# Expert unit capacity reduced from 256 to 224 tokens, with the routed-expert path retiled to two tiles of 112 rows

A Trainium2 kernel in raw Bass, reviewed for correctness before it was run.

## The reference

~~~python
import numpy as np
import jax
import jax.numpy as jnp
def _softmax(x, axis=-1):
    return jax.nn.softmax(x, axis=axis)
def _gelu(x):
    return jax.nn.gelu(x, approximate=True)
def _silu(x):
    return jax.nn.silu(x)
def _sigmoid(x):
    return jax.nn.sigmoid(x)
def _layernorm(x, axis=-1, eps=1e-05):
    m = jnp.mean(x, axis=axis, keepdims=True)
    v = jnp.var(x, axis=axis, keepdims=True)
    return (x - m) / jnp.sqrt(v + eps)
def _scatter_add(tgt, idx, src, axis=0):
    return tgt.at[idx].add(src)
def _segment_sum(src, seg, n):
    return jax.ops.segment_sum(src, seg, n)
kernel_name = 'mk_flamingo_gated_d1_seqx_r4_d6f9ee'
def setup_inputs(seed: int=0):
    np.random.seed(seed)
    _w = jnp.asarray
    def _rec_inputs():
        import jax
        import jax.numpy as jnp
        _rk = jax.random.key(seed)
        x = 7.22e-05 + 1 * jax.random.normal(jax.random.fold_in(_rk, 1), (16, 100, 512), jnp.float32)
        _lenS = 100 - jax.random.randint(jax.random.fold_in(_rk, 7), (16,), 0, max(1, 100 // 4) + 1, jnp.int32)
        _lenS2 = 361 - jax.random.randint(jax.random.fold_in(_rk, 8), (16,), 0, max(1, 361 // 4) + 1, jnp.int32)
        _ctx_512P = jax.random.normal(jax.random.fold_in(_rk, 11), (16, 16, 128), jnp.float32)
        _ctx_512c = jax.random.dirichlet(jax.random.fold_in(_rk, 511), 0.3 * jnp.ones((16,), jnp.float32), (16, 361))
        _ctx_512t = jnp.einsum('bsk,bkd->bsd', _ctx_512c, _ctx_512P)
        _ctx_512t = _ctx_512t * jax.lax.rsqrt(jnp.mean(jnp.square(_ctx_512t)) + 1e-12) * 0.953939
        ctx_512 = -0.000514642 + 1.00011 * (_ctx_512t + 0.3 * jax.random.normal(jax.random.fold_in(_rk, 611), (16, 361, 128), jnp.float32))
        _g = jax.random.normal(jax.random.fold_in(_rk, 9001), (2, 1), jnp.float32)
        _g = jnp.sign(_g) * jnp.maximum(jnp.abs(_g), 1.0) + (_g == 0) * 1.0
        g_xattn = _g[0]
        g_ffn = _g[1]
        return (x, ctx_512, g_xattn, g_ffn)
    x, ctx_512, g_xattn, g_ffn = _rec_inputs()
    def _L0_xattn_setup():
        import jax, jax.numpy as jnp
        import numpy as np
        B, S, H, NH, L = (2, 512, 512, 16, 128)
        HD = H // NH
        key = jax.random.key(seed)
        k1, k2, k3, k4, k5 = jax.random.split(key, 5)
        scale = 0.02
        return {'q': jax.random.normal(k1, (B, S, H), dtype=jnp.float32), 'latent_kv': jax.random.normal(k2, (B, S, L), dtype=jnp.float32), 'Wq': jax.random.normal(k3, (H, H), dtype=jnp.float32) * scale, 'Wkv_expand': jax.random.normal(k4, (2 * H, L), dtype=jnp.float32) * scale, 'Wout': jax.random.normal(k5, (H, H), dtype=jnp.float32) * scale}
    _L0_xattn_all = _L0_xattn_setup()
    _L0_xattn_in = {k: v for k, v in _L0_xattn_all.items() if k in ('Wq', 'Wkv_expand', 'Wout')}
    del _L0_xattn_all
    def _L0_ffn_setup():
        import jax, jax.numpy as jnp
        import numpy as np
        H, I, E = (512, 1024, 8)
        B, S = (2, 512)
        key = jax.random.key(seed)
        ks = jax.random.split(key, 5)
        scale = 0.02
        return {'hidden_states': jax.random.normal(ks[0], (B, S, H), dtype=jnp.float32), 'router_w': jax.random.normal(ks[1], (H, E), dtype=jnp.float32) * scale, 'gate_w': jax.random.normal(ks[2], (E, H, I), dtype=jnp.float32) * scale, 'up_w': jax.random.normal(ks[3], (E, H, I), dtype=jnp.float32) * scale, 'down_w': jax.random.normal(ks[4], (E, I, H), dtype=jnp.float32) * scale}
    _L0_ffn_all = _L0_ffn_setup()
    _L0_ffn_in = {k: v for k, v in _L0_ffn_all.items() if k in ('router_w', 'gate_w', 'up_w', 'down_w')}
    del _L0_ffn_all
    return {'x': x, 'ctx_512': ctx_512, 'g_xattn': g_xattn, 'g_ffn': g_ffn, 'L0_xattn_Wq': _L0_xattn_in['Wq'], 'L0_xattn_Wkv_expand': _L0_xattn_in['Wkv_expand'], 'L0_xattn_Wout': _L0_xattn_in['Wout'], 'L0_ffn_router_w': _L0_ffn_in['router_w'], 'L0_ffn_gate_w': _L0_ffn_in['gate_w'], 'L0_ffn_up_w': _L0_ffn_in['up_w'], 'L0_ffn_down_w': _L0_ffn_in['down_w']}
def reference(x, ctx_512, g_xattn, g_ffn, L0_xattn_Wq, L0_xattn_Wkv_expand, L0_xattn_Wout, L0_ffn_router_w, L0_ffn_gate_w, L0_ffn_up_w, L0_ffn_down_w):
    import jax
    import jax.numpy as jnp
    def _L0_xattn_ref(q, latent_kv, Wq, Wkv_expand, Wout):
        import jax, jax.numpy as jnp
        import numpy as np
        B, S, H, NH, L = (2, 512, 512, 16, 128)
        HD = H // NH
        b, sq, _ = q.shape
        sk = latent_kv.shape[1]
        qp = q @ Wq.T
        kv = latent_kv @ Wkv_expand.T
        k, v = jnp.split(kv, 2, axis=-1)
        qh = qp.reshape(b, sq, NH, HD).transpose(0, 2, 1, 3)
        kh = k.reshape(b, sk, NH, HD).transpose(0, 2, 1, 3)
        vh = v.reshape(b, sk, NH, HD).transpose(0, 2, 1, 3)
        inv_sqrt_d = 1.0 / jnp.sqrt(jnp.float32(HD))
        scores = jnp.einsum('bhqd,bhkd->bhqk', qh, kh) * inv_sqrt_d
        causal = jnp.tril(jnp.ones((sq, sk), dtype=bool))
        scores = jnp.where(causal, scores, jnp.finfo(scores.dtype).min)
        attn = jax.nn.softmax(scores, axis=-1)
        out = jnp.einsum('bhqk,bhkd->bhqd', attn, vh)
        out = out.transpose(0, 2, 1, 3).reshape(b, sq, H)
        return out @ Wout.T
    def _L0_ffn_ref(hidden_states, router_w, gate_w, up_w, down_w):
        import jax, jax.numpy as jnp
        import numpy as np
        H, I, E = (512, 1024, 8)
        B, S = (2, 512)
        hidden_shape = hidden_states.shape
        x = hidden_states.reshape(-1, hidden_shape[-1])
        route = jax.nn.sigmoid(x @ router_w)
        max_ind = jnp.argmax(route, axis=1)
        max_prob = jnp.take_along_axis(route, max_ind[:, None], axis=1)
        out = jnp.zeros_like(x)
        num_experts = gate_w.shape[0]
        for e in range(num_experts):
            mask = (max_ind == e)[:, None]
            h = jax.nn.silu(x @ gate_w[e]) * (x @ up_w[e])
            out = out + jnp.where(mask, h @ down_w[e], 0.0)
        out = out * max_prob
        return out.reshape(hidden_shape)
    x = x + jnp.tanh(g_xattn[0]) * _L0_xattn_ref(_layernorm(x, axis=-1), ctx_512, L0_xattn_Wq, L0_xattn_Wkv_expand, L0_xattn_Wout)
    x = x + jnp.tanh(g_ffn[0]) * _L0_ffn_ref(_layernorm(x, axis=-1), L0_ffn_router_w, L0_ffn_gate_w, L0_ffn_up_w, L0_ffn_down_w)
    return x
_drawn_inputs = setup_inputs
def setup_inputs(seed=0):
    import zlib
    import numpy as np
    out = dict(_drawn_inputs(seed))
    spreads = {}
    factors = {'L0_xattn_Wq': 27.611}
    for name, (base, spread) in spreads.items():
        noise = np.random.default_rng([zlib.crc32(name.encode()), seed]).standard_normal(out[name].shape)
        drawn = base * np.exp(spread * noise) if base else spread * noise
        out[name] = jnp.asarray(drawn.astype(out[name].dtype))
    for name, factor in factors.items():
        out[name] = (out[name] * factor).astype(out[name].dtype)
    return out
~~~

## The kernel before

This version passed the check below.

Parts that the change does not touch are left out, as marked.

~~~python
from contextlib import ExitStack
import concourse.bass as bass
from concourse import mybir
F32 = mybir.dt.float32
F32R = mybir.dt.float32r
BF16 = mybir.dt.bfloat16
I32 = mybir.dt.int32
ALU = mybir.AluOpType
ACT = mybir.ActivationFunctionType
AX = mybir.AxisListType
P = 128
BANK = 512
EPS = 1e-5
MASKED = -3.0e38
OUT_OF_BOUNDS = 1 << 20
class Signal:
    def __init__(self, sem, per, credit=0):
        self.sem, self.per, self.credit = sem, per, credit
    def after(self, turn, count):
        return turn * self.per + (self.credit + count)
class Chain:
    def __init__(self, eng, sem, per):
        self.eng, self.sem, self.per = eng, sem, per
        self.turn, self.base, self.count = 0, 0, 0
    def begin(self, turn, base):
        self.turn, self.base, self.count = turn, base, 0
    def add(self, ins):
        ins.then_inc(self.sem, 1)
        self.count += 1
    def settle(self):
        if self.count:
            self.eng.wait_ge(self.sem, self.turn * self.per + (self.base + self.count))
    def link(self, ins):
        self.add(ins)
        self.settle()
def flamingo_block(nc, x, ctx, g_xattn, g_ffn, Wq, Wkv, Wout, router_w, gate_w, up_w, down_w, out):
    B, S, H = x.shape
    L = ctx.shape[2]
    E, _, I = gate_w.shape
    HD = 32
    NH = H // HD
    T = B * S
    KC = H // P
    CB = 4
    NCH = B // CB
    CT = CB * S
    HP = P // HD
    NT = CB * KC
    SCALE = HD ** -0.5
    CAP = 256
    TT = CAP // P
    BLOCKS = -(-T // CAP)
    SLOTS = BLOCKS * CAP
    MORE = E * (BLOCKS - 1)
    UNITS_MAX = E + (T - E) // CAP
    NJ = 4
    JW = I // NJ
    JC = JW // P
    DEEP = 3
    SOONER = 2
    SPARE_FROM = 14
    KEEP = HP + 2
    XW = H + 8
    assert L == P and H == KC * P and CB * S <= BANK and JW * KC == JC * H == 1024
    xf = x.rearrange("b s d -> (b s) d")
    x_chunk = x.rearrange("(c i) s d -> c s i d", i=CB)
    ctx_chunk = ctx[:, 0:S, :].rearrange("(c i) s d -> c s i d", i=CB)
    of = out.rearrange("b s d -> (b s) d")
    x1_rows = nc.dram_tensor("x1_rows", [T, XW], F32, kind="Internal").ap()
    x2_rows = nc.dram_tensor("x2_rows", [T, H], F32, kind="Internal").ap()
    token_table = nc.dram_tensor("token_table", [E * SLOTS, 1], I32, kind="Internal").ap()
    unit_table = nc.dram_tensor("unit_table", [UNITS_MAX, 2], I32, kind="Internal").ap()
    st = ExitStack()
    with st:
        def sb(name, shape, dt):
            return st.enter_context(nc.sbuf_tensor(name, shape, dt))
        def sem(name):
            return st.enter_context(nc.semaphore(name))
# ... lines 79 to 147 left out
        more_units = sb("more_units", [P, 1], I32)
        units = sb("units", [1, 2 * UNITS_MAX], I32)
        staging = sb("staging", [P, max(2 * 3 * 1024, KC * CB * HP * S)], F32)
        raw = staging[:, 0:2 * 3 * 1024].rearrange("p (s w n) -> p s w n", s=2, w=3)
        keys_b = staging[:, 0:KC * CB * HP * S].rearrange("p (m i j s) -> p m i j s", m=KC, i=CB, j=HP)
        gu_hi = sb("gu_hi", [P, 2, 2, KC, JW], F32R)
        gu_lo = sb("gu_lo", [P, 2, 2, KC, JW], F32R)
        idx_next = sb("idx_next", [P, TT], I32)
        idx_now = sb("idx_now", [P, TT], I32)
        slot_of = sb("slot_of", [P, TT, P], F32)
        tok_less = sb("tok_less", [P, CB], F32)
        idx_f = sb("idx_f", [P, TT], F32)
        dn_hi, dn_lo = (w[:].rearrange("p (s k) n -> p s k n", s=2) for w in (wq_hi, wq_lo))
        h_hi, h_lo = (w[:].rearrange("p (s k n) -> p s k n", s=2, k=JC) for w in (wkv_hi, wkv_lo))
        xg = x2
        x1g = x1
        rows = xn
        silu_g = qT[:, 2:4, 0:JC * CAP // 2]
        h_f = qT[:, 0:2, 0:JC * CAP // 2]
        wq_raw = raw[:, 0, 0:2, :].rearrange("p a b -> p (a b)").rearrange("p (o i) -> p o i", o=KC)
        wo_raw = x2[:]
        wkv_raw = raw[:, 0, 2, :].rearrange("p (r l) -> p r l", l=L)
        banks = [st.enter_context(nc.psum_tensor(f"bank{i}", [P, BANK], F32)) for i in range(8)]
        score_b, turn_b, out_b, misc_b = banks[0:3], banks[3:5], banks[5:7], banks[7]
        class Part:
            def __init__(self, number, first, stop, bank):
                self.number, self.first, self.stop, self.count = number, first, stop, stop - first
                self.batches = slice(first, stop)
                self.scale, self.slot_i, self.tok_i = (b[stop - first < CB] for b in (scales, slots, toks))
                self.logits = bank[0:E, first * S:stop * S]
# ... lines 178 to 187 left out
        token_b = misc_b, out_b[1], misc_b, out_b[1]
        last_row_b, found_b = banks[0:4], out_b[0]
        in_unit = pT[:].rearrange("p a j s -> p (a j s)")[:, 0:CB * CAP].rearrange("p (i t q) -> p i t q", i=CB, t=TT)
        gate_b, up_b, y_b, xT_b = banks[0:2], banks[2:4], banks[4:6], banks[6:8]
# ... lines 192 to 265 left out
        CONSTS = 19
        block = st.enter_context(nc.Block())
        @block.sync
        def _(sp):
# ... lines 270 to 278 left out
            def load_chunk(c):
                sp.wait_ge(xn_done.sem, xn_done.after(c, 0))
                sp.dma_start(xt[0:S], x_chunk[bass.ds(c, 1)].rearrange("c s i d -> (c s) i d")).then_inc(xt_loaded.sem, 16)
                sp.wait_ge(cT_ready.sem, cT_ready.after(c, 0))
                sp.dma_start(ctx_t[0:S], ctx_chunk[bass.ds(c, 1)].rearrange("c s i d -> (c s) i d")).then_inc(ctx_loaded.sem, 16)
            def load_residual(c, i):
                sp.wait_ge(x1_done.sem, x1_done.after(c, i - 1))
                sp.dma_start(xr[0:S, i % 2, :], xf[bass.ds(c * CT + i * S, S), :]).then_inc(xr_loaded[i % 2].sem, 16)
            def store_x1(c):
                sp.wait_ge(x1_done.sem, x1_done.after(c, CB))
                sp.dma_start(x1_rows[bass.ds(c * CT, CT), 0:H].rearrange("(i s) d -> s i d", s=S), x1[0:S, :, 0:H]
                             ).then_inc(rows_stored.sem, 16)
            def store_x2(c):
                sp.wait_ge(x2_done.sem, x2_done.after(c, CB))
                sp.dma_start(x2_rows[bass.ds(c * CT, CT), :].rearrange("(i s) d -> s i d", s=S), x2[0:S]).then_inc(rows_stored.sem, 16)
            def rows_of_chunk(c, load_next):
                for i in range(2, CB):
# ... lines 296 to 335 left out
        def _(pool):
            for s in (xn_done, probs, unit_sent):
                pool.sem_inc(s.sem, s.credit)
            nc.gpsimd.memset(ident[:], 0.0).then_inc(consts, 1)
            nc.gpsimd.memset(eye[:], 0.0).then_inc(consts, 1)
            nc.gpsimd.memset(mask[:], 0.0).then_inc(consts, 1)
# ... lines 342 to 345 left out
            pool.wait_ge(consts, 7)
            nc.gpsimd.affine_select(out=ident[:], in_=ident[:], compare_op=ALU.not_equal, fill=1.0, base=0,
                                    pattern=[[-1, P]], channel_multiplier=1).then_inc(consts, 1)
            nc.gpsimd.affine_select(out=eye[:], in_=eye[:], compare_op=ALU.not_equal, fill=1.0, base=0,
                                    pattern=[[-1, P]], channel_multiplier=1).then_inc(consts, 1)
            nc.gpsimd.affine_select(out=mask[:], in_=mask[:], compare_op=ALU.is_ge, fill=MASKED, base=0,
                                    pattern=[[-1, S]], channel_multiplier=1).then_inc(consts, 1)
            nc.gpsimd.affine_select(out=before[:], in_=before[:], compare_op=ALU.is_ge, fill=0.0, base=-1,
                                    pattern=[[1, S]], channel_multiplier=-1).then_inc(consts, 1)
            nc.gpsimd.affine_select(out=earlier[:], in_=earlier[:], compare_op=ALU.is_ge, fill=0.0, base=-1,
                                    pattern=[[-1, MORE]], channel_multiplier=1).then_inc(consts, 1)
            nc.gpsimd.iota(rev_e[:], [[-1, E]], base=E, channel_multiplier=0,
                           allow_small_or_imprecise_dtypes=True).then_inc(consts, 1)
            nc.gpsimd.iota(next_slot[:], [[SLOTS, E]], base=0, channel_multiplier=0,
                           allow_small_or_imprecise_dtypes=True).then_inc(consts, 1)
            nc.gpsimd.iota(thr[:], [[SLOTS, E], [CAP, BLOCKS - 1]], base=CAP, channel_multiplier=0,
                           allow_small_or_imprecise_dtypes=True).then_inc(consts, 1)
            nc.gpsimd.iota(slot_of[:], [[1, TT], [TT, P]], base=0, channel_multiplier=0,
                           allow_small_or_imprecise_dtypes=True).then_inc(consts, 1)
            nc.gpsimd.iota(tok_f[:], [[S, CB]], base=0, channel_multiplier=1,
                           allow_small_or_imprecise_dtypes=True).then_inc(consts, 1)
            nc.gpsimd.iota(first_rows[:, 0:1], [[0, 1]], base=0, channel_multiplier=1).then_inc(consts, 1)
            nc.gpsimd.iota(first_rows[:, 1:2], [[0, 1]], base=0, channel_multiplier=SLOTS).then_inc(consts, 1)
            pool.wait_ge(consts, CONSTS)
            nc.gpsimd.memset(staging[:, 3 * 1024:], 0.0).then_inc(keys_zeroed, 1)
            nc.gpsimd.dma_start(token_table.rearrange("(p n) o -> p (n o)", p=P), empty[:]).then_inc(tok_scattered.sem, 16)
            nc.gpsimd.dma_start(unit_table[0:E, :], first_rows[:]).then_inc(tok_scattered.sem, 16)
            nc.gpsimd.dma_start(unit_table[E:UNITS_MAX, :], first_rows[0:UNITS_MAX - E, :]).then_inc(tok_scattered.sem, 16)
            def normalise(dst, src, ln, i):
                return nc.gpsimd.tensor_scalar(dst[0:S, i, :], src[0:S, i, 0:H], ln.rstd[0:S, i:i + 1],
                                               ln.shift[0:S, i:i + 1], ALU.mult, ALU.add)
            def normalise_tokens(c, i):
                if i == 0:
# ... lines 379 to 387 left out
            def scatter_tokens(c, part):
                pool.wait_ge(slots_done.sem, slots_done.after(c, part.number + 1))
                pool.sem_inc(wait_passed, 1)
                for i in range(part.first, part.stop):
                    nc.gpsimd.indirect_dma_start(token_table, bass.IndirectOffsetOnAxis(ap=part.slot_i[0:S, i:i + 1], axis=0),
                                                 part.tok_i[0:S, i:i + 1], None).then_inc(tok_scattered.sem, 16)
            def store_scale(c, part):
                nc.gpsimd.dma_start(x1_rows[bass.ds(c * CT, CT), H:XW].rearrange("(i s) d -> s i d", s=S), part.scale[0:S]
                                    ).then_inc(tok_scattered.sem, 16)
            def attend(c, first, last):
# ... lines 398 to 400 left out
                for n in range(NT):
                    pool.wait_ge(inv_done.sem, inv_done.after(c, n + 1))
                    pool.wait_ge(pT_ready.sem, pT_ready.after(c, n + 1 - DEEP))
                    nc.gpsimd.tensor_tensor(pn[0:S, n % DEEP], pr[0:S, n % 2],
                                            inv[0:S, n % DEEP].unsqueeze(2).to_broadcast([S, HP, S]),
                                            ALU.mult).then_inc(probs.sem, 1)
                    if 4 <= n < 4 + CB and not first:
                        normalise_rows(c - 1, n - 4)
# ... lines 409 to 416 left out
            pool.wait_ge(w_turned, 6)
            nc.gpsimd.memset(staging[:, 0:3 * 1024], 0.0).then_inc(keys_zeroed, 1)
            nc.gpsimd.memset(x1[:], 0.0).then_inc(x1_cleared, 1)
            pool.wait_ge(tok_scattered.sem, tok_scattered.after(0, 0))
            attend(0, True, False)
            with pool.Fori(0, NCH - 2) as c:
                attend(c + 1, False, False)
            attend(NCH - 1, False, True)
            pool.wait_ge(tok_scattered.sem, tok_scattered.after(NCH - 1, 0))
            nc.gpsimd.dma_start(idx_now[:], token_table[0:CAP, :].rearrange("(p t) o -> p (t o)", p=P)).then_inc(early_loaded, 16)
            def gather_tokens(u):
                for t in range(TT):
                    nc.gpsimd.indirect_dma_start(xg[:, t, :], None, x2_rows,
                                                 bass.IndirectOffsetOnAxis(ap=idx_next[:, t:t + 1], axis=0),
                                                 bounds_check=T - 1, oob_is_err=False).then_inc(xg_loaded.sem, 16)
            def gather_next(base, u):
                pool.wait_ge(g_lo_done.sem, g_lo_done.after(u, 0))
                nc.gpsimd.dma_start(idx_next[:], token_table[bass.ds(base, CAP), :].rearrange("(p t) o -> p (t o)", p=P)
                                    ).then_inc(idx_next_loaded.sem, 16)
                pool.wait_ge(idx_next_loaded.sem, idx_next_loaded.after(u - 1, 16))
                pool.sem_inc(wait_passed, 1)
                gather_tokens(u)
            def gather_now(base, u):
                nc.gpsimd.dma_start(idx_now[:], token_table[bass.ds(base, CAP), :].rearrange("(p t) o -> p (t o)", p=P)
                                    ).then_inc(idx_now_loaded.sem, 16)
                pool.wait_ge(idx_now_loaded.sem, idx_now_loaded.after(u, 16))
                pool.sem_inc(wait_passed, 1)
                for t in range(TT):
                    nc.gpsimd.indirect_dma_start(x1g[:, t, :], None, x1_rows,
                                                 bass.IndirectOffsetOnAxis(ap=idx_now[:, t:t + 1], axis=0),
                                                 bounds_check=T - 1, oob_is_err=False).then_inc(x1g_loaded.sem, 16)
            def send_rows(u):
                for t in range(TT):
                    pool.wait_ge(rows_done.sem, rows_done.after(u, t + 1))
                    pool.sem_inc(wait_passed, 1)
                    nc.gpsimd.indirect_dma_start(of, bass.IndirectOffsetOnAxis(ap=idx_now[:, t:t + 1], axis=0),
                                                 rows[:, t, :], None, bounds_check=T - 1,
                                                 oob_is_err=False).then_inc(rows_sent.sem, 16)
            def wait_sent(u):
                pool.wait_ge(rows_sent.sem, rows_sent.after(u, 16 * TT))
                pool.sem_inc(unit_sent.sem, 1)
            def first_slot(u):
                return pool.value_load(units[0:1, bass.ds(u * 2 + 1, 1)], min_val=0, max_val=slot_max)
            slot_max = E * SLOTS - CAP
            pool.wait_ge(rows_stored.sem, rows_stored.after(NCH, 0))
            pool.wait_ge(first_known, 1)
            pool.sem_inc(wait_passed, 1)
            gather_tokens(0)
            pool.wait_ge(early_loaded, 16)
            for part in last_parts:
                scatter_tokens(NCH - 1, part)
            store_scale(NCH - 1, last_parts[1])
            pool.wait_ge(rows_known, 1)
            nc.gpsimd.indirect_dma_start(unit_table, bass.IndirectOffsetOnAxis(ap=u_slot[0:MORE, :], axis=0),
                                         unit_row[0:MORE, :], None, bounds_check=UNITS_MAX - 1,
                                         oob_is_err=False).then_inc(units_scattered, 16)
            pool.wait_ge(units_scattered, 16)
# ... lines 474 to 491 left out
        def _(act):
            def copy(dst, src):
                return nc.scalar.activation(dst, src, ACT.Copy)
            for s in (exp_done, silu_done, h_hi_done):
                act.sem_inc(s.sem, s.credit)
            def split_weights(n):
                act.wait_ge(w_turned, n + 1)
                dst = wq_hi[:, n, :] if n < KC else wkv_hi[:, (n - 4) * 512:(n - 3) * 512] if n < 6 else wo_hi[:, n - 6, :]
                copy(dst, weight_b[n][:]).then_inc(w_hi_done, 1)
            def split_token(c, i, bank):
                act.wait_ge(xT_ready.sem, xT_ready.after(c, i + 1))
                copy(x_hi[:, :, i * S:(i + 1) * S],
                     bank[:, 0:KC * S].rearrange("p (k s) -> p k s", k=KC)).then_inc(x_hi_done.sem, 1)
            def split_context(c, bank=misc_b):
                act.wait_ge(cT_ready.sem, cT_ready.after(c, 1))
                copy(c_hi[:], bank[:, 0:CT]).then_inc(c_hi_done.sem, 1)
            def keep(c, t):
                act.wait_ge(kq_ready.sem, kq_ready.after(c, t + 1))
# ... lines 510 to 517 left out
            def keep_values(c, i):
                act.wait_ge(v_ready.sem, v_ready.after(c, i + 1))
                copy(v[0:S, i].rearrange("p h d -> p (h d)"), turn_b[i % 2][0:S, :]).then_inc(v_done.sem, 1)
            def split_output(c, i):
                act.wait_ge(o_ready.sem, o_ready.after(c, i + 1))
                act.wait_ge(y_ready.sem, y_ready.after(c, i))
                copy(ao_hi[:], out_b[i % 2][:, 0:KC * S].rearrange("p (k s) -> p k s", k=KC)).then_inc(ao_hi_done.sem, 1)
            def keep_normed(c, i, bank=misc_b):
                act.wait_ge(x2T_ready.sem, x2T_ready.after(c, i + 1))
# ... lines 527 to 561 left out
            def split(u, j, w):
# ... lines 563 to 567 left out
                else:
                    act.wait_ge(dn_done.sem, dn_done.after(u, j - 1))
                    dst = dn_hi[:, s]
                copy(dst, raw[:, s, w, :].rearrange("p (k n) -> p k n", k=KC if w < 2 else JC)).then_inc(w_hi[w].sem, 1)
            for n in range(6):
                split_weights(n)
# ... lines 574 to 592 left out
                for i in range(part.first, part.stop):
                    keep_normed(NCH - 1, i, last_row_b[i])
                act.wait_ge(logits_ready.sem, logits_ready.after(NCH - 1, part.number + 1))
                nc.scalar.activation(ex[0:S, part.batches], part.ex, ACT.Exp, scale=-1.0).then_inc(ex_done.sem, 1)
            for w in range(2):
                split(0, 1, w)
            def split_tokens(u):
                for t in range(TT):
                    act.wait_ge(gT_ready.sem, gT_ready.after(u, t + 1))
                    copy(x_hi[:, :, t * P:(t + 1) * P], xT_b[t][:].rearrange("p (k s) -> p k s", k=KC)
                         ).then_inc(g_hi_done.sem, 1)
            def step(u, j):
                act.wait_ge(gu_ready.sem, gu_ready.after(u, j + 1))
                act.wait_ge(h_done.sem, h_done.after(u, j))
                nc.scalar.activation(silu_g, gate_b[j % 2][:].rearrange("p (a n) -> p a n", a=2), ACT.Silu
                                     ).then_inc(silu_done.sem, 1)
                act.wait_ge(h_done.sem, h_done.after(u, j + 1))
                act.wait_ge(dn_done.sem, dn_done.after(u, j - 1))
                copy(h_hi[:, j % 2], h_f).then_inc(h_hi_done.sem, 1)
                split(u, j, 2)
            split_tokens(0)
            step(0, 0)
            act.wait_ge(units_loaded, 16)
            more = act.value_load(more_units[0:1, 0:1], min_val=0, max_val=UNITS_MAX - E)
            with act.Fori(0, more + (E - 1)) as u:
                for j in range(1, NJ):
                    for w in range(2):
                        split(*((u, j + 1) if j + 1 < NJ else (u + 1, 0)), w)
# ... lines 621 to 634 left out
        def _(dve):
            PER_CHUNK = 54
            chain = Chain(dve, dve_chain, PER_CHUNK)
            link = chain.link
            def lo_part(dst, src, hi):
                return nc.vector.tensor_tensor(dst, src, hi.bitcast(F32), ALU.subtract)
            def norm_step(ln, part, b=slice(0, CB)):
                mean, var, nhv, tmp, rstd, shift = (t[0:S, b] for t in (ln.mean, ln.var, ln.nhv, ln.tmp, ln.rstd, ln.shift))
                even_mean, even_m2, odd_mean, odd_m2 = (ln.bn[0:S, b, k] for k in (1, 2, 4, 5))
# ... lines 644 to 667 left out
            NORM_STEPS = 16
            for s in (pT_copied, x1_done, rank_used, h_done, h_lo_done, g_lo_done, rows_done, *w_lo):
                dve.sem_inc(s.sem, s.credit)
            def split_weights(n):
                dve.wait_ge(w_hi_done, n + 1)
                hi, lo = ((wq_hi[:, n, :], wq_lo[:, n, :]) if n < KC else
                          (wkv_hi[:, (n - 4) * 512:(n - 3) * 512], wkv_lo[:, (n - 4) * 512:(n - 3) * 512]) if n < 6 else
                          (wo_hi[:, n - 6, :], wo_lo[:, n - 6, :]))
                lo_part(lo, weight_b[n][:], hi).then_inc(w_lo_done, 1)
            def stats(c, i):
                if i == 0:
# ... lines 679 to 681 left out
            def split_token(c, i, bank):
                dve.wait_ge(x_hi_done.sem, x_hi_done.after(c, i + 1))
                lo_part(x_lo[:, :, i * S:(i + 1) * S], bank[:, 0:KC * S].rearrange("p (k s) -> p k s", k=KC),
                        x_hi[:, :, i * S:(i + 1) * S]).then_inc(x_lo_done.sem, 1)
            def split_context(c, bank=misc_b):
                dve.wait_ge(c_hi_done.sem, c_hi_done.after(c, 1))
                lo_part(c_lo[:], bank[:, 0:CT], c_hi[:]).then_inc(c_lo_done.sem, 1)
            def residual(c, i):
                dve.wait_ge(y_ready.sem, y_ready.after(c, i + 1))
                dve.wait_ge(xr_loaded[i % 2].sem, xr_loaded[i % 2].after(c, 16 * (i // 2 + 1)))
                dve.wait_ge(rows_stored.sem, rows_stored.after(c, 0))
                nc.vector.scalar_tensor_tensor(out=x1[0:S, i, 0:H], in0=out_b[i % 2][0:S, :], scalar=tanh_x[0:S, 0:1],
                                               in1=xr[0:S, i % 2, :], op0=ALU.mult, op1=ALU.add).then_inc(x1_done.sem, 1)
                dve.wait_ge(x1_done.sem, x1_done.after(c, i + 1))
                link(nc.vector.bn_stats(norm2.bn[0:S, i, :], x1[0:S, i, 0:H]))
            def low_output(c, i):
                dve.wait_ge(ao_hi_done.sem, ao_hi_done.after(c, i + 1))
                lo_part(ao_lo[:], out_b[i % 2][:, 0:KC * S].rearrange("p (k s) -> p k s", k=KC), ao_hi[:]).then_inc(ao_lo_done.sem, 1)
            def split(u, j, w):
                s = j % 2
                dve.wait_ge(w_hi[w].sem, w_hi[w].after(u, j + 1))
                hi, lo = (gu_hi[:, s, w], gu_lo[:, s, w]) if w < 2 else (dn_hi[:, s], dn_lo[:, s])
                lo_part(lo, raw[:, s, w, :].rearrange("p (k n) -> p k n", k=KC if w < 2 else JC), hi).then_inc(w_lo[w].sem, 1)
            def choose(c, part, k):
                b, n = part.batches, part.count
# ... lines 707 to 735 left out
            CHOOSE_STEPS = 10
# ... lines 737 to 753 left out
            PLACE_STEPS = 6
# ... lines 755 to 760 left out
            NORM_SPLIT = 4
# ... lines 762 to 859 left out
            for i in range(part1.first, part1.stop):
                nc.vector.tensor_scalar(x2[0:S, i, :], x1[0:S, i, 0:H], norm2.rstd[0:S, i:i + 1], norm2.shift[0:S, i:i + 1],
                                        ALU.mult, ALU.add).then_inc(x2_done.sem, 1)
            chain.add(nc.vector.tensor_copy(toks[1][0:S], tok_f[0:S]))
            chain.add(nc.vector.tensor_scalar(tok_less[0:S], tok_f[0:S], -float(OUT_OF_BOUNDS), None, ALU.add))
            for part in last_parts:
                if part.number:
                    for k in range(8):
                        settled(choose, NCH - 1, part, k)
                for k in range(PLACE_STEPS):
                    settled(place, NCH - 1, part, k)
                    if k == 2:
                        chain.settle()
                        nc.vector.tensor_tensor(in_unit[0:S, part.batches].rearrange("p i t q -> p i (t q)"),
                                                slot_f[0:S, part.batches].unsqueeze(2).to_broadcast([S, part.count, CAP]),
                                                slot_of[0:S].rearrange("p t q -> p (t q)").unsqueeze(1).to_broadcast([S, part.count, CAP]),
                                                ALU.is_equal).then_inc(in_unit_done, 1)
                if part.number == 0:
                    split(0, 0, 1)
            dve.wait_ge(early_loaded, 16)
            link(nc.vector.tensor_copy(idx_f[:], idx_now[:]))
            split(0, 1, 0)
            dve.wait_ge(found, 1)
            link(nc.vector.tensor_tensor(idx_f[:], idx_f[:], found_b[:, 0:TT], ALU.add))
            nc.vector.tensor_copy(idx_next[:], idx_f[:]).then_inc(first_known, 1)
            split(0, 1, 1)
            link(nc.vector.tensor_tensor(picked[0:MORE], thr[0:MORE], ident[0:MORE, 0:MORE], ALU.mult))
            link(nc.vector.tensor_reduce(u_rank[0:MORE], picked[0:MORE], AX.X, ALU.add))
            link(nc.vector.tensor_copy(unit_row[0:MORE, 1:2], u_rank[0:MORE]))
            link(nc.vector.tensor_tensor(valid[0:MORE], ident[0:MORE, 0:MORE].rearrange("p (e k) -> p e k", e=E),
                                         rev_e[0:MORE].unsqueeze(2).to_broadcast([MORE, E, BLOCKS - 1]), ALU.mult))
            link(nc.vector.tensor_reduce(u_valid[0:MORE], valid[0:MORE].rearrange("p e k -> p (e k)"), AX.X, ALU.add))
            link(nc.vector.tensor_scalar(unit_row[0:MORE, 0:1], u_valid[0:MORE], -1.0, float(E), ALU.mult, ALU.add))
            link(nc.vector.tensor_tensor(valid[0:MORE], next_slot[0:MORE].unsqueeze(2).to_broadcast([MORE, E, BLOCKS - 1]),
                                         thr[0:MORE].rearrange("p (e k) -> p e k", e=E), ALU.is_gt))
            vflat = valid[0:MORE].rearrange("p e k -> p (e k)")
            link(nc.vector.tensor_reduce(u_count[0:MORE], vflat, AX.X, ALU.add))
            link(nc.vector.tensor_copy(more_units[0:MORE], u_count[0:MORE]))
            link(nc.vector.tensor_tensor(picked[0:MORE], vflat, earlier[0:MORE], ALU.mult))
            link(nc.vector.tensor_reduce(u_rank[0:MORE], picked[0:MORE], AX.X, ALU.add))
            link(nc.vector.tensor_tensor(picked[0:MORE], vflat, ident[0:MORE, 0:MORE], ALU.mult))
            link(nc.vector.tensor_reduce(u_valid[0:MORE], picked[0:MORE], AX.X, ALU.add))
            link(nc.vector.tensor_scalar(u_valid[0:MORE], u_valid[0:MORE], -float(OUT_OF_BOUNDS), float(E + OUT_OF_BOUNDS),
                                         ALU.mult, ALU.add))
            link(nc.vector.tensor_tensor(u_rank[0:MORE], u_rank[0:MORE], u_valid[0:MORE], ALU.add))
            nc.vector.tensor_copy(u_slot[0:MORE], u_rank[0:MORE]).then_inc(rows_known, 1)
            def split_tokens(u):
                for t in range(TT):
                    dve.wait_ge(g_hi_done.sem, g_hi_done.after(u, t + 1))
                    lo_part(x_lo[:, :, t * P:(t + 1) * P], xT_b[t][:].rearrange("p (k s) -> p k s", k=KC),
                            x_hi[:, :, t * P:(t + 1) * P]).then_inc(g_lo_done.sem, 1)
            def step(u, j):
                dve.wait_ge(silu_done.sem, silu_done.after(u, j + 1))
                dve.wait_ge(h_hi_done.sem, h_hi_done.after(u, j))
                dve.wait_ge(h_lo_done.sem, h_lo_done.after(u, j))
                nc.vector.tensor_tensor(h_f, silu_g, up_b[j % 2][:].rearrange("p (a n) -> p a n", a=2), ALU.mult
                                        ).then_inc(h_done.sem, 1)
                dve.wait_ge(h_hi_done.sem, h_hi_done.after(u, j + 1))
                lo_part(h_lo[:, j % 2], h_f, h_hi[:, j % 2]).then_inc(h_lo_done.sem, 1)
                split(u, j, 2)
            def finish(u):
                dve.wait_ge(x1g_loaded.sem, x1g_loaded.after(u, 16 * TT))
                dve.wait_ge(unit_sent.sem, unit_sent.after(u, 0))
                for t in range(TT):
                    if t < TT - 1:
                        dve.wait_ge(y_done.sem, y_done.after(u, t + 1))
                    else:
                        dve.wait_ge(dn_done.sem, dn_done.after(u, NJ))
                    nc.vector.scalar_tensor_tensor(out=rows[:, t, :], in0=y_b[t][:], scalar=x1g[:, t, H:H + 1],
                                                   in1=x1g[:, t, 0:H], op0=ALU.mult, op1=ALU.add).then_inc(rows_done.sem, 1)
            split_tokens(0)
            step(0, 0)
            dve.wait_ge(units_loaded, 16)
            more = dve.value_load(more_units[0:1, 0:1], min_val=0, max_val=UNITS_MAX - E)
            with dve.Fori(0, more + (E - 1)) as u:
                for j in range(1, NJ):
                    for w in range(2):
                        split(*((u, j + 1) if j + 1 < NJ else (u + 1, 0)), w)
                    if j == NJ - 1:
# ... lines 939 to 952 left out
        def _(pe):
            def three(dst, a, b, first, last):
                nc.tensor.matmul(dst, a[0], b[0], start=first, stop=False)
                nc.tensor.matmul(dst, a[0], b[1], start=False, stop=False)
# ... lines 957 to 1075 left out
            def turn_logits(c):
                pe.wait_ge(ex_t_done.sem, ex_t_done.after(c, 1))
                pe.sem_inc(pe_wait_passed, 1)
                for i in range(CB):
                    ins = nc.tensor.transpose(whole.ex_b[i], ex_t[:, i * S:(i + 1) * S], ident[0:E, 0:E])
                ins.then_inc(ex_ready.sem, 1)
            def rank(c, part):
                pe.wait_ge(hot_done.sem, hot_done.after(c, part.number + 1))
                nc.tensor.matmul(part.rank_from[part.first], before[0:S, :], hot[0:S, part.batches].rearrange("p i e -> p (i e)"),
                                 start=True, stop=False, skip_group_check=True)
                for i in range(part.first, part.stop - 1):
                    nc.tensor.matmul(part.rank_from[i + 1], ones[0:S, :],
                                     hot[0:S, i:i + 1, :].to_broadcast([S, part.stop - 1 - i, E]), start=False, stop=False,
                                     skip_group_check=True)
                for i in range(part.first, part.stop):
                    ins = nc.tensor.matmul(part.total, ones[0:S, :], hot[0:S, i, :], start=False,
                                           stop=i == part.stop - 1, skip_group_check=True)
                ins.then_inc(rank_ready.sem, 1)
            def find(part):
                pe.wait_ge(in_unit_done, part.number + 1)
                for i in range(part.first, part.stop):
                    for t in range(TT):
                        ins = nc.tensor.matmul(found_b[:, t:t + 1], in_unit[0:S, i, t, :], tok_less[0:S, i:i + 1],
                                               start=i == 0 and t == 0, stop=i == CB - 1, skip_group_check=True)
                if part.stop == CB:
                    ins.then_inc(found, 1)
            def attend(c, first, last):
                sooner = SOONER if last else 0
                for n in range(DEEP):
                    scores(c, n)
                    if n:
                        values(c, n)
# ... lines 1108 to 1162 left out
                route_part(NCH - 1, part)
            find(last_parts[0])
            rank(NCH - 1, last_parts[1])
            find(last_parts[1])
            def turn_tokens(u):
                pe.wait_ge(xg_loaded.sem, xg_loaded.after(u, 16 * TT))
                pe.wait_ge(g_lo_done.sem, g_lo_done.after(u, 0))
                for t in range(TT):
                    for k in range(KC):
                        ins = nc.tensor.transpose(xT_b[t][:, k * P:(k + 1) * P], xg[:, t, k * P:(k + 1) * P], ident[:])
                    ins.then_inc(gT_ready.sem, 1)
            def gate_up(u, j):
                s = j % 2
                if j == 0:
                    pe.wait_ge(g_lo_done.sem, g_lo_done.after(u, TT))
                for w, bank in ((0, gate_b[s]), (1, up_b[s])):
                    pe.wait_ge(w_lo[w].sem, w_lo[w].after(u, j + 1))
                    if w == 0:
                        pe.wait_ge(silu_done.sem, silu_done.after(u, j - 1))
                    else:
                        pe.wait_ge(h_done.sem, h_done.after(u, j - 1))
                    for m in range(JC):
                        for k in range(KC):
                            r = slice(m * P, (m + 1) * P)
                            ins = three(bank[:, m * CAP:(m + 1) * CAP], (gu_hi[:, s, w, k, r], gu_lo[:, s, w, k, r]),
                                        (x_hi[:, k, 0:CAP], x_lo[:, k, 0:CAP]), k == 0, k == KC - 1)
                ins.then_inc(gu_ready.sem, 1)
            def down(u, j):
                s = j % 2
                pe.wait_ge(w_lo[2].sem, w_lo[2].after(u, j + 1))
                pe.wait_ge(h_lo_done.sem, h_lo_done.after(u, j + 1))
                if j == 0:
                    pe.wait_ge(rows_done.sem, rows_done.after(u, 0))
                for t in range(TT):
                    for k in range(JC):
                        r = slice(t * P, (t + 1) * P)
                        ins = three(y_b[t][:], (h_hi[:, s, k, r], h_lo[:, s, k, r]), (dn_hi[:, s, k, :], dn_lo[:, s, k, :]),
                                    j == 0 and k == 0, j == NJ - 1 and k == JC - 1)
                    if j == NJ - 1 and t < TT - 1:
                        ins.then_inc(y_done.sem, 1)
                ins.then_inc(dn_done.sem, 1)
            turn_tokens(0)
            gate_up(0, 0)
            pe.wait_ge(units_loaded, 16)
            more = pe.value_load(more_units[0:1, 0:1], min_val=0, max_val=UNITS_MAX - E)
            with pe.Fori(0, more + (E - 1)) as u:
# ... lines 1209 to 1225 left out
_INS = ["x", "ctx_512", "g_xattn", "g_ffn", "L0_xattn_Wq", "L0_xattn_Wkv_expand", "L0_xattn_Wout", "L0_ffn_router_w",
        "L0_ffn_gate_w", "L0_ffn_up_w", "L0_ffn_down_w"]
def kernel(**inputs):
# ... lines 1229 to 1233 left out
    for name in _INS:
        a = np.ascontiguousarray(inputs[name])
        arrays[f"in_{name}"] = a
        args.append(nc.dram_tensor(f"in_{name}", a.shape, mybir.dt.from_np(a.dtype), kind="ExternalInput").ap())
    out = nc.dram_tensor("out_x", inputs["x"].shape, F32, kind="ExternalOutput").ap()
# ... lines 1239 to 1242 left out
~~~

## The change

The expert phase processes tokens in fixed-size units, and with about 200 tokens per expert a 256-slot unit wastes work on padding. The change shrinks a unit to 224 slots, held as two token tiles of 112 rows (`TR = CAP // TT`) instead of two of 128. Index loads, gathers, transposes, hi/lo splits, gate/up, down and the final scatter are all narrowed to match. Block, slot and unit counts follow from `CAP`.

~~~diff
--- before.py
+++ after.py
@@ -46,10 +46,11 @@
     CT = CB * S
     HP = P // HD
     NT = CB * KC
     SCALE = HD ** -0.5
-    CAP = 256
-    TT = CAP // P
+    CAP = 224
+    TT = 2
+    TR = CAP // TT
     BLOCKS = -(-T // CAP)
     SLOTS = BLOCKS * CAP
     MORE = E * (BLOCKS - 1)
     UNITS_MAX = E + (T - E) // CAP
@@ -153,18 +154,18 @@
         gu_hi = sb("gu_hi", [P, 2, 2, KC, JW], F32R)
         gu_lo = sb("gu_lo", [P, 2, 2, KC, JW], F32R)
         idx_next = sb("idx_next", [P, TT], I32)
         idx_now = sb("idx_now", [P, TT], I32)
-        slot_of = sb("slot_of", [P, TT, P], F32)
+        slot_of = sb("slot_of", [P, TT, TR], F32)
         tok_less = sb("tok_less", [P, CB], F32)
         idx_f = sb("idx_f", [P, TT], F32)
         dn_hi, dn_lo = (w[:].rearrange("p (s k) n -> p s k n", s=2) for w in (wq_hi, wq_lo))
         h_hi, h_lo = (w[:].rearrange("p (s k n) -> p s k n", s=2, k=JC) for w in (wkv_hi, wkv_lo))
         xg = x2
         x1g = x1
         rows = xn
-        silu_g = qT[:, 2:4, 0:JC * CAP // 2]
-        h_f = qT[:, 0:2, 0:JC * CAP // 2]
+        silu_g = qT[:, 2:4, 0:CAP]
+        h_f = qT[:, 0:2, 0:CAP]
         wq_raw = raw[:, 0, 0:2, :].rearrange("p a b -> p (a b)").rearrange("p (o i) -> p o i", o=KC)
         wo_raw = x2[:]
         wkv_raw = raw[:, 0, 2, :].rearrange("p (r l) -> p r l", l=L)
         banks = [st.enter_context(nc.psum_tensor(f"bank{i}", [P, BANK], F32)) for i in range(8)]
@@ -359,9 +360,9 @@
             nc.gpsimd.iota(next_slot[:], [[SLOTS, E]], base=0, channel_multiplier=0,
                            allow_small_or_imprecise_dtypes=True).then_inc(consts, 1)
             nc.gpsimd.iota(thr[:], [[SLOTS, E], [CAP, BLOCKS - 1]], base=CAP, channel_multiplier=0,
                            allow_small_or_imprecise_dtypes=True).then_inc(consts, 1)
-            nc.gpsimd.iota(slot_of[:], [[1, TT], [TT, P]], base=0, channel_multiplier=0,
+            nc.gpsimd.iota(slot_of[:], [[1, TT], [TT, TR]], base=0, channel_multiplier=0,
                            allow_small_or_imprecise_dtypes=True).then_inc(consts, 1)
             nc.gpsimd.iota(tok_f[:], [[S, CB]], base=0, channel_multiplier=1,
                            allow_small_or_imprecise_dtypes=True).then_inc(consts, 1)
             nc.gpsimd.iota(first_rows[:, 0:1], [[0, 1]], base=0, channel_multiplier=1).then_inc(consts, 1)
@@ -422,36 +423,36 @@
             with pool.Fori(0, NCH - 2) as c:
                 attend(c + 1, False, False)
             attend(NCH - 1, False, True)
             pool.wait_ge(tok_scattered.sem, tok_scattered.after(NCH - 1, 0))
-            nc.gpsimd.dma_start(idx_now[:], token_table[0:CAP, :].rearrange("(p t) o -> p (t o)", p=P)).then_inc(early_loaded, 16)
+            nc.gpsimd.dma_start(idx_now[0:TR], token_table[0:CAP, :].rearrange("(p t) o -> p (t o)", p=TR)).then_inc(early_loaded, 16)
             def gather_tokens(u):
                 for t in range(TT):
-                    nc.gpsimd.indirect_dma_start(xg[:, t, :], None, x2_rows,
-                                                 bass.IndirectOffsetOnAxis(ap=idx_next[:, t:t + 1], axis=0),
+                    nc.gpsimd.indirect_dma_start(xg[0:TR, t, :], None, x2_rows,
+                                                 bass.IndirectOffsetOnAxis(ap=idx_next[0:TR, t:t + 1], axis=0),
                                                  bounds_check=T - 1, oob_is_err=False).then_inc(xg_loaded.sem, 16)
             def gather_next(base, u):
                 pool.wait_ge(g_lo_done.sem, g_lo_done.after(u, 0))
-                nc.gpsimd.dma_start(idx_next[:], token_table[bass.ds(base, CAP), :].rearrange("(p t) o -> p (t o)", p=P)
+                nc.gpsimd.dma_start(idx_next[0:TR], token_table[bass.ds(base, CAP), :].rearrange("(p t) o -> p (t o)", p=TR)
                                     ).then_inc(idx_next_loaded.sem, 16)
                 pool.wait_ge(idx_next_loaded.sem, idx_next_loaded.after(u - 1, 16))
                 pool.sem_inc(wait_passed, 1)
                 gather_tokens(u)
             def gather_now(base, u):
-                nc.gpsimd.dma_start(idx_now[:], token_table[bass.ds(base, CAP), :].rearrange("(p t) o -> p (t o)", p=P)
+                nc.gpsimd.dma_start(idx_now[0:TR], token_table[bass.ds(base, CAP), :].rearrange("(p t) o -> p (t o)", p=TR)
                                     ).then_inc(idx_now_loaded.sem, 16)
                 pool.wait_ge(idx_now_loaded.sem, idx_now_loaded.after(u, 16))
                 pool.sem_inc(wait_passed, 1)
                 for t in range(TT):
-                    nc.gpsimd.indirect_dma_start(x1g[:, t, :], None, x1_rows,
-                                                 bass.IndirectOffsetOnAxis(ap=idx_now[:, t:t + 1], axis=0),
+                    nc.gpsimd.indirect_dma_start(x1g[0:TR, t, :], None, x1_rows,
+                                                 bass.IndirectOffsetOnAxis(ap=idx_now[0:TR, t:t + 1], axis=0),
                                                  bounds_check=T - 1, oob_is_err=False).then_inc(x1g_loaded.sem, 16)
             def send_rows(u):
                 for t in range(TT):
                     pool.wait_ge(rows_done.sem, rows_done.after(u, t + 1))
                     pool.sem_inc(wait_passed, 1)
-                    nc.gpsimd.indirect_dma_start(of, bass.IndirectOffsetOnAxis(ap=idx_now[:, t:t + 1], axis=0),
-                                                 rows[:, t, :], None, bounds_check=T - 1,
+                    nc.gpsimd.indirect_dma_start(of, bass.IndirectOffsetOnAxis(ap=idx_now[0:TR, t:t + 1], axis=0),
+                                                 rows[0:TR, t, :], None, bounds_check=T - 1,
                                                  oob_is_err=False).then_inc(rows_sent.sem, 16)
             def wait_sent(u):
                 pool.wait_ge(rows_sent.sem, rows_sent.after(u, 16 * TT))
                 pool.sem_inc(unit_sent.sem, 1)
@@ -598,18 +599,18 @@
                 split(0, 1, w)
             def split_tokens(u):
                 for t in range(TT):
                     act.wait_ge(gT_ready.sem, gT_ready.after(u, t + 1))
-                    copy(x_hi[:, :, t * P:(t + 1) * P], xT_b[t][:].rearrange("p (k s) -> p k s", k=KC)
+                    copy(x_hi[:, :, t * TR:(t + 1) * TR], xT_b[t][:, 0:KC * TR].rearrange("p (k s) -> p k s", k=KC)
                          ).then_inc(g_hi_done.sem, 1)
             def step(u, j):
                 act.wait_ge(gu_ready.sem, gu_ready.after(u, j + 1))
                 act.wait_ge(h_done.sem, h_done.after(u, j))
-                nc.scalar.activation(silu_g, gate_b[j % 2][:].rearrange("p (a n) -> p a n", a=2), ACT.Silu
+                nc.scalar.activation(silu_g, gate_b[j % 2][:, 0:JC * CAP].rearrange("p (a n) -> p a n", a=JC), ACT.Silu
                                      ).then_inc(silu_done.sem, 1)
                 act.wait_ge(h_done.sem, h_done.after(u, j + 1))
                 act.wait_ge(dn_done.sem, dn_done.after(u, j - 1))
-                copy(h_hi[:, j % 2], h_f).then_inc(h_hi_done.sem, 1)
+                copy(h_hi[:, j % 2, :, 0:CAP], h_f).then_inc(h_hi_done.sem, 1)
                 split(u, j, 2)
             split_tokens(0)
             step(0, 0)
             act.wait_ge(units_loaded, 16)
@@ -876,13 +877,13 @@
                                                 ALU.is_equal).then_inc(in_unit_done, 1)
                 if part.number == 0:
                     split(0, 0, 1)
             dve.wait_ge(early_loaded, 16)
-            link(nc.vector.tensor_copy(idx_f[:], idx_now[:]))
+            link(nc.vector.tensor_copy(idx_f[0:TR], idx_now[0:TR]))
             split(0, 1, 0)
             dve.wait_ge(found, 1)
-            link(nc.vector.tensor_tensor(idx_f[:], idx_f[:], found_b[:, 0:TT], ALU.add))
-            nc.vector.tensor_copy(idx_next[:], idx_f[:]).then_inc(first_known, 1)
+            link(nc.vector.tensor_tensor(idx_f[0:TR], idx_f[0:TR], found_b[0:TR, 0:TT], ALU.add))
+            nc.vector.tensor_copy(idx_next[0:TR], idx_f[0:TR]).then_inc(first_known, 1)
             split(0, 1, 1)
             link(nc.vector.tensor_tensor(picked[0:MORE], thr[0:MORE], ident[0:MORE, 0:MORE], ALU.mult))
             link(nc.vector.tensor_reduce(u_rank[0:MORE], picked[0:MORE], AX.X, ALU.add))
             link(nc.vector.tensor_copy(unit_row[0:MORE, 1:2], u_rank[0:MORE]))
@@ -905,18 +906,18 @@
             nc.vector.tensor_copy(u_slot[0:MORE], u_rank[0:MORE]).then_inc(rows_known, 1)
             def split_tokens(u):
                 for t in range(TT):
                     dve.wait_ge(g_hi_done.sem, g_hi_done.after(u, t + 1))
-                    lo_part(x_lo[:, :, t * P:(t + 1) * P], xT_b[t][:].rearrange("p (k s) -> p k s", k=KC),
-                            x_hi[:, :, t * P:(t + 1) * P]).then_inc(g_lo_done.sem, 1)
+                    lo_part(x_lo[:, :, t * TR:(t + 1) * TR], xT_b[t][:, 0:KC * TR].rearrange("p (k s) -> p k s", k=KC),
+                            x_hi[:, :, t * TR:(t + 1) * TR]).then_inc(g_lo_done.sem, 1)
             def step(u, j):
                 dve.wait_ge(silu_done.sem, silu_done.after(u, j + 1))
                 dve.wait_ge(h_hi_done.sem, h_hi_done.after(u, j))
                 dve.wait_ge(h_lo_done.sem, h_lo_done.after(u, j))
-                nc.vector.tensor_tensor(h_f, silu_g, up_b[j % 2][:].rearrange("p (a n) -> p a n", a=2), ALU.mult
+                nc.vector.tensor_tensor(h_f, silu_g, up_b[j % 2][:, 0:JC * CAP].rearrange("p (a n) -> p a n", a=JC), ALU.mult
                                         ).then_inc(h_done.sem, 1)
                 dve.wait_ge(h_hi_done.sem, h_hi_done.after(u, j + 1))
-                lo_part(h_lo[:, j % 2], h_f, h_hi[:, j % 2]).then_inc(h_lo_done.sem, 1)
+                lo_part(h_lo[:, j % 2, :, 0:CAP], h_f, h_hi[:, j % 2, :, 0:CAP]).then_inc(h_lo_done.sem, 1)
                 split(u, j, 2)
             def finish(u):
                 dve.wait_ge(x1g_loaded.sem, x1g_loaded.after(u, 16 * TT))
                 dve.wait_ge(unit_sent.sem, unit_sent.after(u, 0))
@@ -924,10 +925,10 @@
                     if t < TT - 1:
                         dve.wait_ge(y_done.sem, y_done.after(u, t + 1))
                     else:
                         dve.wait_ge(dn_done.sem, dn_done.after(u, NJ))
-                    nc.vector.scalar_tensor_tensor(out=rows[:, t, :], in0=y_b[t][:], scalar=x1g[:, t, H:H + 1],
-                                                   in1=x1g[:, t, 0:H], op0=ALU.mult, op1=ALU.add).then_inc(rows_done.sem, 1)
+                    nc.vector.scalar_tensor_tensor(out=rows[0:TR, t, :], in0=y_b[t][0:TR, :], scalar=x1g[0:TR, t, H:H + 1],
+                                                   in1=x1g[0:TR, t, 0:H], op0=ALU.mult, op1=ALU.add).then_inc(rows_done.sem, 1)
             split_tokens(0)
             step(0, 0)
             dve.wait_ge(units_loaded, 16)
             more = dve.value_load(more_units[0:1, 0:1], min_val=0, max_val=UNITS_MAX - E)
@@ -1094,9 +1095,9 @@
             def find(part):
                 pe.wait_ge(in_unit_done, part.number + 1)
                 for i in range(part.first, part.stop):
                     for t in range(TT):
-                        ins = nc.tensor.matmul(found_b[:, t:t + 1], in_unit[0:S, i, t, :], tok_less[0:S, i:i + 1],
+                        ins = nc.tensor.matmul(found_b[0:TR, t:t + 1], in_unit[0:S, i, t, :], tok_less[0:S, i:i + 1],
                                                start=i == 0 and t == 0, stop=i == CB - 1, skip_group_check=True)
                 if part.stop == CB:
                     ins.then_inc(found, 1)
             def attend(c, first, last):
@@ -1168,9 +1169,9 @@
                 pe.wait_ge(xg_loaded.sem, xg_loaded.after(u, 16 * TT))
                 pe.wait_ge(g_lo_done.sem, g_lo_done.after(u, 0))
                 for t in range(TT):
                     for k in range(KC):
-                        ins = nc.tensor.transpose(xT_b[t][:, k * P:(k + 1) * P], xg[:, t, k * P:(k + 1) * P], ident[:])
+                        ins = nc.tensor.transpose(xT_b[t][:, k * TR:(k + 1) * TR], xg[0:TR, t, k * P:(k + 1) * P], ident[0:TR, 0:TR])
                     ins.then_inc(gT_ready.sem, 1)
             def gate_up(u, j):
                 s = j % 2
                 if j == 0:
@@ -1194,10 +1195,10 @@
                 if j == 0:
                     pe.wait_ge(rows_done.sem, rows_done.after(u, 0))
                 for t in range(TT):
                     for k in range(JC):
-                        r = slice(t * P, (t + 1) * P)
-                        ins = three(y_b[t][:], (h_hi[:, s, k, r], h_lo[:, s, k, r]), (dn_hi[:, s, k, :], dn_lo[:, s, k, :]),
+                        r = slice(t * TR, (t + 1) * TR)
+                        ins = three(y_b[t][0:TR, :], (h_hi[:, s, k, r], h_lo[:, s, k, r]), (dn_hi[:, s, k, :], dn_lo[:, s, k, :]),
                                     j == 0 and k == 0, j == NJ - 1 and k == JC - 1)
                     if j == NJ - 1 and t < TT - 1:
                         ins.then_inc(y_done.sem, 1)
                 ins.then_inc(dn_done.sem, 1)
~~~

## The check

The check is the build for the chip, then a run in the instruction-level simulator with its race detector on. The run must end, and the outputs must be finite and agree with the reference within bounds. The ways it can end:

A. it passes
B. a data race: two accesses to the same memory (SBUF, PSUM or DRAM) that nothing orders, a PSUM bank conflict among them
C. a semaphore race: a wait that different increments can meet, or an increment or clear that is not ordered with a wait and can change what the wait sees
D. deadlock or hang: instructions wait on each other for ever, whether the build finds the cycle, the simulator stops, or the run times out
E. NaN or inf turns up in an output or on the way
F. wrong values: finite, but they differ from the reference by more than the check allows
G. a read of memory that was never written or still holds another tile's data, or an access out of bounds
H. the build refuses the kernel: no space, an operand or instruction that the hardware rules do not allow, or a check of the builder such as low-precision accumulation
I. the chip stops the program with an error

## The review, before the run

**Derived sizes.** T = 1600 and E = 8.
- `BLOCKS` goes from 7 to ceil(1600/224) = 8, so `SLOTS` = 8·224 = 1792, the same as 7·256. `token_table` keeps 14336 rows and its split over 128 partitions stays at 112 each.
- `MORE` goes from 48 to 56. That is below S = 100, so `next_slot[0:MORE]` stays within the token partitions.
- `UNITS_MAX` = 8 + 1592//224 = 15. The worst real need is all tokens on one expert: floor(1599/224) = 7 extra units, total 15, which fits.
- The default fill `first_rows[0:UNITS_MAX - E]` takes 7 of 8 rows.
- `slot_max` = 14336 − 224 = 14112. The largest `thr` is 7·1792 + 7·224 = 14112, so it is just in range.

**Slot layout.** Slot number is 2·p + t. The load `"(p t) o -> p (t o)", p=TR` and the iota `[[1, TT], [TT, TR]]` agree. `in_unit` takes 4·224 = 896 columns of `pT` and splits as (4, 2, 112). `find` writes `found_b[0:TR, t:t+1]` from a [100, 112] stationary, and the add and copy into `idx_next` use `0:TR`.

**`in_unit` over `pT`.** Part 0 covers a prefix of its former range. Part 1's start moves down from `first`·256 to `first`·224. With 400 columns per `pT` slot, it begins in the same slot for `first` = 1, 2 or 3. No new head slot is touched, so the old ordering still covers it.

**Transpose and split.** The input is [112, 128], the identity `ident[0:TR, 0:TR]`, and the output [128, 112] at `k * TR`. Four of these fill columns 0:448 of `xT_b[t]`, and both splits read exactly `0:KC * TR`. `x_hi`/`x_lo` get columns 0:112 and 112:224. `gate_up` reads `0:CAP`, so no unwritten or stale column enters.

**Gate/up banks.** m = 0 writes 0:224 and m = 1 writes 224:448. SiLU and the product read `[:, 0:JC * CAP]` with `a=JC`. The second group's start clears only written-bits after the first group has finished, as before. `silu_g` and `h_f` are [128, 2, 224].

**h_hi/h_lo.** The views keep n = 256. Writers use `0:CAP` and `down` reads `t * TR` slices up to 224, so the gap 224:256 is never read.

**Down and finish.** `y_b[t][0:TR, :]` is written and read on the same 112 partitions. A float32r output of 112 rows is no odder than the existing 100-row outputs in the attention half. Moving widths of 224 are even and stay inside one bank.

**Gather and scatter.** `xg`, `x1g`, `rows` and both index tiles use `0:TR` at every visible use. Padded entries are skipped by the bounds check, and their rows hold finite leftovers: Wout or earlier rows in `x2`, zeros or earlier rows in `x1`. Their results are not sent. Partitions 112–127 of the index tiles are unwritten but also unread.

**Semaphores.** `TT` stays 2, so counts such as `16 * TT`, `t + 1` and `after(u, TT)` are unchanged. No instruction is added or removed, so `CONSTS` = 19 still holds. Every edited access stays behind its former wait, on the same bank and a smaller footprint.

**Space.** `slot_of` shrinks by 128 bytes per partition. The MORE-wide tiles grow by 32 bytes each, so space is no concern.

**Least trusted place.** This is the overflow path. Mean load is 200 per expert, so 224 makes `more` > 0 much likelier than 256 did. Worked through:
- `valid` is next_slot > thr.
- The rank uses `earlier` (j < p).
- The target row is E + rank when valid and out of bounds otherwise.
- Expert is E − rev_e = e, and the base is `thr`.

Expert, base and row all come out right. All shown compute engines take the same `more + (E - 1)` trips through the same body, so an extra unit is just another trip. The remaining doubt is any omitted line that still assumes 128 rows per tile.

Chances: A 0.89, B 0.02, C 0.01, D 0.01, E 0.01, F 0.03, G 0.01, H 0.02, I 0.00.

Forecast: A.

## The result

The version passed the check. It also gave the right result on a Trainium2 chip.

## Which parts matter

Each of these was run through the same check:

- the change without its part at lines 363 to 434 (from `nc.gpsimd.iota(slot_of[:], [[1, TT], [TT, P]], base=0, channel_multipl`) of the kernel before: was refused by the build ("ValueError: Cannot solve for t in group ["p", "t"]. input_dims = [["p", "t"], ["o"]], input_shape = [224, 1], assignments = {"p": 128} /   line 1240, in kernel: flamingo_block(nc, *args, out) /   line 336, in flamingo_block: @block.gpsimd")
- the change without its part at lines 440 to 453 (from `nc.gpsimd.dma_start(idx_now[:], token_table[bass.ds(base, CAP), :].rea`) of the kernel before: was refused by the build ("ValueError: Cannot solve for t in group ["p", "t"]. input_dims = [["p", "t"], ["o"]], input_shape = [224, 1], assignments = {"p": 128} /   line 1240, in kernel: flamingo_block(nc, *args, out) /   line 336, in flamingo_block: @block.gpsimd")
- the change without its part at lines 880 to 918 (from `link(nc.vector.tensor_copy(idx_f[:], idx_now[:]))`) of the kernel before: was refused by the build ("AssertionError: tensor_tensor free size mismatch: AP[0] has 448 elements per partition, AP[2] has 512 elements per partition /   line 1240, in kernel: flamingo_block(nc, *args, out) /   line 635, in flamingo_block: @block.vector")

## Why

**Slot numbering.** Each unit now has 224 slots, and slot number 2·p + t must mean the same thing everywhere.
- The index loads use `"(p t) o -> p (t o)", p=TR` and the compare table uses `[[1, TT], [TT, TR]]`, so the two agree.
- Two runs with parts left out bear on the loads. With `p=128` the build stops, because 224 rows cannot be split over 128 partitions.
- In the first of those runs the stale `slot_of` iota stands earlier in the same block, yet the message is about the load. The old pattern therefore did not stop the build at that point; what it would do to the numbers is not run.

**Token columns.** The transpose writes `k * TR` blocks of 112, so `xT_b[t]` is filled over columns 0:448. Both splits read `0:KC * TR` and place tile t at `t * TR`.
- `gate_up` reads `x_hi[:, k, 0:CAP]` and `down` takes `slice(t * TR, (t + 1) * TR)`. Row p of `y_b[t]` is therefore slot 2·p + t, which matches `x1g[0:TR, t]` and `idx_now[0:TR, t:t + 1]`.
- The third run put back the old lines 880 to 918 of the vector block. It was refused for 448 against 512 elements, which fits the `h_f` multiply against the whole of `up_b[j % 2]`.
- In that run the old `lo_part` of `split_tokens` balances at 512 against 512, and `split_tokens(0)` comes before `step(0, 0)`. The builder's shape check did not stop there.
- That old split kept alone would thus mix up token columns and take in columns 448:512, past what the transposes write. That slip alone is not run.

**Partitions 112 to 127.** The index tiles are loaded on `0:TR` only, and at every printed use they are read on `0:TR`. A leftover `idx_now[:]` or `idx_next[:, t:t + 1]` would read partitions that the loads no longer write (the third run put `idx_now[:]` back, but it stopped in the build, so the read itself was not run). The transpose contracts over `xg[0:TR, ...]` with `ident[0:TR, 0:TR]`, so the rows of `x2` on partitions 112 to 127 cannot enter.

**PSUM.** In the gate/up banks, m = 0 takes columns 0:224 and m = 1 takes 224:448. The start of the second group clears written-bits and not data, after the first group has finished.
- `found_b` starts once, with `i == 0 and t == 0`. The skill's PSUM page says the clear is rounded up to whole 32-partition quadrants, so 112 rows still cover all four.
- The `t = 1` column then finds clear bits and overwrites.

**Counts and order.** `TT` stays 2 and no instruction is added, so `16 * TT`, `t + 1` and `CONSTS = 19` keep their meaning. Had `TT` stayed `CAP // P`, it would be 1 and the unit would lose half its tiles. Each edited access keeps its old wait, for example `xg_loaded.after(u, 16 * TT)` before the transposes.

**Derived bounds.**
- `SLOTS` is 8·224 = 1792, as before.
- `MORE` is 56.
- `UNITS_MAX` is 15, and the worst load needs 8 + 1599 // 224 = 15.
- The largest `thr` is 224 + 7·1792 + 6·224 = 14112, which equals `slot_max`.

**Not settled.** How many overflow units the checked inputs produced is not shown. The left-out lines, including the declarations of `x_hi` and `pT` and the body of `place`, are vouched for only by the pass and the chip run. No run here gives the speed.

## On a chip

The version also gave the right result on a Trainium2 chip, so for that run the output values do not rest on the simulator alone. Other inputs, such as one that fills all 15 units, and other timings are not run. The skill's PSUM page says the chip raises no error when one group's start clears another's written-bits, so on a chip a fault of that kind between the two halves sharing a gate/up bank would show only in a comparison of values.

## The review in hindsight

The forecast was right. What decided it was following one slot, 2·p + t, through load, compare table, transpose, split, `down` and scatter. Noting that `TT` stays 2, which leaves the printed semaphore counts alone, and that every edited access stays behind its former wait, carried the ordering.

The bounds were worked with numbers, and the least trusted place, the overflow path, was a fair choice, since a smaller unit can send more experts there.

One real flaw is the phrase "A float32r output of 112 rows". The printed banks are `F32`; float32r is the type of the split weight operands such as `gu_hi`, so the remark about outputs was misworded, though the conclusion stands. The `pT` step used 400 columns per slot, which is inferred from the axis names of a view in the code and not from a printed declaration.

The review did not separate the edits that a shape check would catch from those that would build silently. The runs with parts left out show edits of the first kind, and old lines such as the `slot_of` iota that the builder passed before it stopped elsewhere.

## What to carry to other kernels

When a tile height stops being 128, follow one element's number through every layout that holds it: index load, compare table, transpose, column slices, output rows and scatter. Do not count on the builder to find a stale height: here it refused a split that does not divide and an elementwise size mismatch, but it did not stop at an edit that used the old size on both sides. Recompute every bound derived from the size, and check whether the tile count that enters semaphore waits has changed. For PSUM outputs of fewer than 128 rows, remember that written-bits go by whole 32-partition quadrants.
